# A change to a kernel

A Trainium2 kernel in raw Bass. Each change is traced through the code before it is run; then its result is given, and at the end why.

## The inputs

From the reference program:

~~~python
kernel_name = 'mk_sandwich_d1_jaxref_r8_60c4e7'
~~~

The reference program's inputs, by name, type and shape:

~~~text
L0_attn_x: float32 [2, 1024, 128]
L0_attn_Wq: float32 [128, 1024]
L0_attn_Wk: float32 [128, 1024]
L0_attn_Wv: float32 [128, 1024]
L0_attn_Wo: float32 [1024, 128]
L0_attn_bo: float32 [128]
L0_attn_rel_pos_bias: float32 [16, 128]
L0_ffn_Wfc_s: float32 [128, 512]
L0_ffn_bfc_s: float32 [512]
L0_ffn_Wproj_s: float32 [512, 128]
L0_ffn_bproj_s: float32 [128]
L0_ffn_Wr: float32 [128, 8]
L0_ffn_Wfc: float32 [8, 128, 512]
L0_ffn_bfc: float32 [8, 512]
L0_ffn_Wproj: float32 [8, 512, 128]
L0_ffn_bproj: float32 [8, 128]
~~~

## The kernel

This version passes the check below. Parts that the changes do not touch are left out, as marked.

~~~python
from contextlib import ExitStack
import concourse.bass as bass
from concourse import mybir
def transformer_block(
    nc: bass.Bass,
    x: bass.AP,
    Wqk: bass.AP,
    Wv: bass.AP,
    Wo2: bass.AP,
    bo: bass.AP,
    rel_steps: bass.AP,
    layer_bias: bass.AP,
    Wfc_s: bass.AP,
    Wproj_s: bass.AP,
    Wr: bass.AP,
    Wfc: bass.AP,
    Wproj: bass.AP,
    out: bass.AP,
):
    f32 = mybir.dt.float32
    f32r = mybir.dt.float32r
    ALU = mybir.AluOpType
    ACT = mybir.ActivationFunctionType
    AX = mybir.AxisListType.X
    P = 128
    B, T, D = x.shape
    H = rel_steps.shape[1]
    HD = Wv.shape[1]
    DH = HD // H
    PAIRS = H // 2
    NB = B * T // P
    QB = T // P
    HI_BY_ACT = 3
    S = B * QB
    CH = 4
    W = CH * P
    NC = QB // CH
    E = Wr.shape[1]
    NE = E + 1
    HID = Wfc_s.shape[1]
    HB = HID // P
    NCH = NB // CH
    EPS = 1e-5
    MASKED = 1e30
    SCALE = -1.0 / DH
    NORMS = ([(0, CH * c) for c in range(NCH)] + [(n, QB * b) for b in range(B) for n in (1, 2)]
# ... lines 47 to 49 left out
    LAG_PE = 2
    LAG_ACT = 2
    LAG_DVE = 2
    GROUPS = [1 if i < CH else 2 for i in range(QB)]
    G_UNIT = sum(GROUPS)
    G_HEAD = B * G_UNIT
    def group_of(s, g):
        return (s // QB) * G_UNIT + sum(GROUPS[: s % QB]) + g
    PV_SLOT = {}
    WO_SLOT = {}
    PV0 = [7, 8, 9, 9]
    PV1 = [11, 11, 12, 12, 12, 13, 13, 13]
    WO = [12, 15]
    SUM = [10, 14]
    INV = [5, 9]
    SUM_SLOT = {QB * b + SUM[c]: (b, c) for b in range(B) for c in range(NC)}
    INV_SLOT = {QB * b + INV[c]: (b, c) for b in range(B) for c in range(NC)}
    QK = [0, 1]
    for _b in range(B):
        for _c, _pv in enumerate((PV0, PV1)):
            for _s in sorted(set(_pv)):
                PV_SLOT[QB * _b + _s] = (_b, _c, _pv.index(_s), len(_pv) - _pv[::-1].index(_s))
            WO_SLOT[QB * _b + WO[_c]] = (_b, _c)
    QK_SLOT = {QK[0]: (0, 1, 0), QK[1]: (0, 1, 1), QB + QK[0]: (1, 0, 0), QB + QK[1]: (1, 0, 1)}
    TAIL = max(WO_SLOT) + 1
    def shared_uses(odd):
        wo = [(t % S, "wo", 0, b, c) for t, (b, c) in WO_SLOT.items() if (t < S) == odd]
        uses = sorted([(t, "qk", n, b, half) for t, (n, b, half) in QK_SLOT.items()] + wo)
        assert len({u[0] for u in uses}) == len(uses)
        return uses
    def half_of(odd):
        return slice(DH, P) if odd else slice(0, DH)
    def in_order(engine, iteration):
        iteration(0, 0, False)
        with engine.Fori(1, PAIRS) as m:
            iteration(m * 2 - 1, m, True)
            iteration(m * 2, m, False)
        iteration(H - 1, PAIRS, True)
    def own_and_carried(slots, s, h, odd=None):
        found = []
        if s + S in slots and not (isinstance(h, int) and h == 0) and odd is not True:
            found.append((h - 1, True, *slots[s + S]))
        if s in slots and odd is not False:
            found.append((h, False, *slots[s]))
        return found
    v_dram = nc.dram_tensor("v_scratch", (B * T, HD), f32, kind="Internal").ap()
    inv_dram = nc.dram_tensor("inv_scratch", (B * NC, W), f32, kind="Internal").ap()
    gate_dram = nc.dram_tensor("gate_scratch", (E, B * T), f32, kind="Internal").ap()
    ctx = ExitStack()
    with ctx:
        def sb(name, shape, dt=f32):
            return ctx.enter_context(nc.sbuf_tensor(name, shape, dt))
        def pb(name, shape):
            return ctx.enter_context(nc.psum_tensor(name, shape, f32))
        def sem(name):
            return ctx.enter_context(nc.semaphore(name))
        x_sb = sb("x_sb", [P, NB, D])
        normed = sb("normed", [P, NB, D])
# ... lines 108 to 121 left out
        v_hl = [sb(f"v_hl{b}", [P, QB, 2 * DH], f32r) for b in range(B)]
        probs = [sb(f"probs{r}", [P, T]) for r in range(4)]
        pT_hi = [sb(f"pT_hi{c}", [P, CH * (c + 1), W], f32r) for c in range(NC)]
        pT_lo = [sb(f"pT_lo{c}", [P, CH * (c + 1), W], f32r) for c in range(NC)]
        qk_raw = [sb(f"qk_raw{i}", [P, W]) for i in range(NC)]
        o_pair = [[sb(f"o_pair{b}{c}", [P, W]) for c in range(NC)] for b in range(B)]
        inv_all = [[sb(f"inv_all{b}{c}", [P, W]) for c in range(NC)] for b in range(B)]
        row_min = sb("row_min", [P, S])
        row_sum = sb("row_sum", [P, S])
        row_inv = sb("row_inv", [P, S])
        ident = sb("ident", [P, P])
        bo_all = sb("bo_all", [P, D])
        stats = sb("stats", [P, NB, 6])
# ... lines 135 to 167 left out
        shift = sb("shift", [P, NB])
        score_ps = pb("score_ps", [P, 2 * T])
        trans_ps = [pb(f"trans_ps{r}", [P, W]) for r in range(2)]
        out_ps = pb("out_ps", [P, W])
        shared_ps = pb("shared_ps", [P, W])
        banks = [score_ps[:, r * W:(r + 1) * W] for r in range(4)]
        moe_out = [shared_ps[:], out_ps[:], banks[0], banks[1]]
        def scores_at(i):
            return P if i == CH else 0
        def scores_of(i):
            return score_ps[:, i * W:(i + 1) * W] if i < CH else score_ps[:, (i % 2) * T + scores_at(i):(i % 2 + 1) * T]
        def scores_before(i):
            banks_of = lambda j: {j} if j < CH else {2 * (j % 2), 2 * (j % 2) + 1}
            return max(j for j in range(i - QB, i) if banks_of(j % QB) & banks_of(i)) + 1
        act_passed = sem("act_passed")
        dve_passed = sem("dve_passed")
# ... lines 184 to 229 left out
        pT_hi_ready = sem("pT_hi_ready")
        pT_ready = sem("pT_ready")
        inv_ready = sem("inv_ready")
        oT_psum = sem("oT_psum")
        far_used = sem("far_used")
        o_copied = sem("o_copied")
        o_summed = sem("o_summed")
        o_ready = sem("o_ready")
        inv_stored = sem("inv_stored")
        inv_loaded = [[sem(f"inv_loaded{b}{c}") for c in range(NC)] for b in range(B)]
        qk_raw_ready = sem("qk_raw_ready")
        sp_passed = sem("sp_passed")
        wo_psum = sem("wo_psum")
        moe_w_loaded = [sem(f"moe_w_loaded{i}") for i in range(2)]
        wfc_hi_done = sem("wfc_hi_done")
# ... lines 245 to 271 left out
        def _(sp):
            def load_x(c):
                sp.dma_start(x_sb[:, CH * c:CH * (c + 1), :],
                             x_blocks[:, CH * c:CH * (c + 1), :]).then_inc(x_loaded[c], 16)
# ... lines 276 to 285 left out
            def store_v(t):
                sp.wait_ge(v_evac_act, t + 1)
                sp.wait_ge(v_evac_dve, t + 1)
                sp.dma_start(v_dram[t * P:(t + 1) * P, :], probs[t % 4][:]).then_inc(v_stored[t % 4], 16)
            def load_v(h, b):
                src = bass.AP(v_dram.tensor, h * DH + b * T * HD, [[HD, P], [P * HD, QB], [1, DH]])
                sp.dma_start(v_raw[b][:], src).then_inc(v_loaded[b], 16)
            def place_q(h, b):
                sp.wait_ge(qk_lo, h * (2 * B) + 2 * b + 2)
                for part in range(2):
                    sp.dma_start(q_hl[b][part * DH:(part + 1) * DH, :].bitcast(f32),
                                 k_hl[b][0:DH, part, :].bitcast(f32)).then_inc(q_copied[b], 16)
            def place_k(h, b):
                sp.wait_ge(q_copied[b], h * 32 + 32)
                sp.dma_start(k_hl[b][0:DH, :, :].bitcast(f32), k_hl[b][DH:P, :, :].bitcast(f32))\
                  .then_inc(k_copied[b], 16)
            def store_inv(h, b, c):
                u = h * (B * NC) + b * NC + c
                sp.wait_ge(inv_ready, u + 1)
                if not (isinstance(h, int) and h == 0):
                    sp.sem_inc(sp_passed, 1)
                    sp.wait_ge(inv_loaded[b][c], h * 16)
                rows = slice(QB * b + CH * c, QB * b + CH * (c + 1))
                sp.dma_start(bass.AP(inv_dram.tensor, (b * NC + c) * W, [[1, P], [P, CH]]), row_inv[:, rows],
                             allow_slow_non_contiguous=True).then_inc(inv_stored, 16)
            def load_inv(h, b, c, m, odd):
                if not odd and (b, c) != (1, 1) and not (isinstance(h, int) and h == 0):
                    sp.wait_ge(o_ready, (m - 1) * (B * NC) + (b * NC + c + 1 if b == 0 else B * NC))
                    sp.sem_inc(sp_passed, 1)
                sp.wait_ge(inv_stored, (h * (B * NC) + b * NC + c) * 16 + 16)
                sp.dma_start(inv_all[b][c][half_of(odd), :],
                             bass.AP(inv_dram.tensor, (b * NC + c) * W, [[0, DH], [1, W]])).then_inc(inv_loaded[b][c], 16)
            def iteration(h, m, odd):
                first, last = isinstance(h, int) and h == 0, isinstance(h, int) and h == H - 1
                if not first:
                    sp.wait_ge(v_ready, h * B)
                load_v(h, 1)
                if not first:
                    store_inv(h - 1, 1, 1)
                    load_inv(h - 1, 1, 1, m, not odd)
                place_q(h, 1)
                place_k(h, 1)
                store_inv(h, 0, 0)
                load_inv(h, 0, 0, m, odd)
                if not last:
                    sp.wait_ge(v_ready, h * B + 1)
                    load_v(h + 1, 0)
                store_inv(h, 0, 1)
                load_inv(h, 0, 1, m, odd)
                if not last:
                    place_q(h + 1, 0)
                    place_k(h + 1, 0)
                store_inv(h, 1, 0)
                load_inv(h, 1, 0, m, odd)
            for t in range(NB):
                store_v(t)
                if t == 5:
                    place_q(0, 0)
                if t == 7:
                    place_k(0, 0)
            for r in range(4):
                sp.wait_ge(v_stored[r], 16 * (NB // 4))
            load_v(0, 0)
            in_order(sp, iteration)
            store_inv(H - 1, 1, 1)
            load_inv(H - 1, 1, 1, PAIRS, True)
            def load_expert(i, wf, wp):
                sp.dma_start(wfc_raw[i], wf).then_inc(moe_w_loaded[i], 16)
                sp.dma_start(wproj_raw[i], wp).then_inc(moe_w_loaded[i], 16)
            sp.wait_ge(v_ready, (H - 1) * B + 1)
            sp.wait_ge(min_ready, (H - 1) * S + QB)
# ... lines 357 to 360 left out
            def expert_src(e):
                return (bass.AP(Wfc.tensor, (e - 1) * (D * HID), [[HID, P], [1, HID]]),
                        bass.AP(Wproj.tensor, (e - 1) * (D * HID), [[D, P], [P * D, HB], [1, D]]))
            def reload(e, i):
                sp.wait_ge(wproj_ready, e - 1)
                load_expert(i, *expert_src(e))
            def load_gates(e, i):
                if not (isinstance(e, int) and e <= 2):
                    sp.wait_ge(gated_ready, (e - 1) * NCH)
                sp.dma_start(gate_rows[i], bass.AP(gate_dram.tensor, (e - 1) * (B * T), [[0, P], [1, B * T]]))\
                  .then_inc(gates_loaded[i], 16)
# ... lines 372 to 383 left out
            for c in range(NCH):
                sp.wait_ge(result_ready, c + 1)
                sp.dma_start(out_blocks[:, CH * c:CH * (c + 1), :],
                             normed[:, CH * c:CH * (c + 1), :]).then_inc(result_stored, 16)
            sp.wait_ge(result_stored, 16 * NCH)
        @block.gpsimd
        def _(pool):
            own = [0]
            def then_wait(ins):
                own[0] += 1
                ins.then_inc(pool_done, 1)
                pool.wait_ge(pool_done, own[0])
            then_wait(pool.memset(ident[:], 0.0))
            pool.affine_select(out=ident[:], in_=ident[:], compare_op=ALU.not_equal, fill=1.0, base=0,
                               pattern=[[-1, P]], channel_multiplier=1).then_inc(ident_ready, 1)
            def root(n, lo, hi):
                pool.wait_ge(var_ready, norms_to(n, lo))
                pool.tensor_tensor(rstd[:, lo:hi], var_eps[:, lo:hi], minus_half[:, lo:hi], ALU.pow).then_inc(root_ready, 1)
            def split_wqk(h):
                pool.sem_inc(pool_passed, 1)
                pool.tensor_copy(wqk_hi, wqk[:, h, :]).then_inc(wqk_hi_done, 1)
                pool.wait_ge(wqk_hi_done, h + 1)
                pool.sem_inc(pool_passed, 1)
                pool.tensor_tensor(wqk_lo, wqk[:, h, :], wqk_hi, ALU.subtract).then_inc(wqk_ready, 1)
            def shape_bias(h):
                then_wait(pool.tensor_scalar(bias_all[:, h, :], bias_all[:, h, :], far[:, h:h + 1], SCALE,
                                             ALU.subtract, ALU.mult))
                near = bias_all[:, h, P:2 * P]
                then_wait(pool.affine_select(out=near, in_=near, compare_op=ALU.is_ge, fill=MASKED, base=0,
                                             pattern=[[-1, P]], channel_multiplier=1))
            def take_bias(h, b):
                pool.sem_inc(pool_passed, 1)
                pool.tensor_copy(bias_b[b][:, T - 2 * P:T], bias_all[:, h, :]).then_inc(bias_ready, 1)
            def zero_pads():
                for c in range(NC):
                    for part in (pT_hi, pT_lo):
                        zero = part[c][:, CH * c + CH - 1, (CH - 2) * P:(CH - 1) * P]
                        pool.tensor_scalar(zero, ident[:], 0.0, None, ALU.mult).then_inc(zeros_ready, 1)
            def split_v(h, b):
                n = h * B + b
                pool.wait_ge(v_loaded[b], h * 16 + 16)
                pool.sem_inc(pool_passed, 1)
                pool.tensor_copy(v_hl[b][:, :, 0:DH], v_raw[b][:]).then_inc(v_hi_done, 1)
                pool.wait_ge(v_hi_done, n + 1)
                pool.tensor_tensor(v_hl[b][:, :, DH:2 * DH], v_raw[b][:], v_hl[b][:, :, 0:DH],
                                   ALU.subtract).then_inc(v_ready, 1)
# ... lines 430 to 441 left out
            def normalise_pair(m, b, c):
                pool.wait_ge(inv_loaded[b][c], m * 32)
                pool.sem_inc(pool_passed, 1)
                pool.wait_ge(o_summed, (m * 2 - 1) * (B * NC) + b * NC + c + 1)
                pool.sem_inc(pool_passed, 1)
                pool.tensor_tensor(o_pair[b][c][:], o_pair[b][c][:], inv_all[b][c][:], ALU.mult).then_inc(o_ready, 1)
            def slot(h, s, carried, last, m, odd):
                for _, _, b, c in own_and_carried(SUM_SLOT, s, h, odd):
                    normalise_pair(m, b, c)
                if s in QK_SLOT:
                    nxt, b, half = QK_SLOT[s]
                    if not (nxt and last):
                        split_qk(h + nxt, b, half)
                if s == 1:
                    if carried:
                        pool.wait_ge(min_ready, h * S)
                    take_bias(h, 1)
                if s == 5:
                    pool.wait_ge(qk_psum, h * (2 * B) + 2 * B)
                    if not last:
                        split_wqk(h + 1)
                    if carried:
                        pool.wait_ge(oT_psum, h * (B * NC))
                    split_v(h, 1)
                if s == 0 and not carried:
                    pool.wait_ge(bias_loaded[1], 16)
                    then_wait(pool.tensor_copy(far[:, 1:H], bias_all[:, 1:H, 0]))
                elif not carried:
                    shape_bias(s)
                if s in (2, QB - 1) and not carried:
                    b = s // (QB - 1)
                    pool.wait_ge(bo_loaded, 16)
                    pool.tensor_copy(acc[:, QB * b:QB * (b + 1), :],
                                     bo_all[:].unsqueeze(1).broadcast_to([P, QB, D])).then_inc(acc_started, 1)
                if s == QB and not last:
                    pool.wait_ge(min_ready, h * S + QB)
                    take_bias(h + 1, 0)
                if s == QB + 5 and not last:
                    pool.wait_ge(oT_psum, h * (B * NC) + NC)
                    split_v(h + 1, 0)
# ... lines 482 to 499 left out
            def iteration(h, m, odd):
                for s in range(S):
                    slot(h, s, not (isinstance(h, int) and h == 0), isinstance(h, int) and h == H - 1, m, odd)
            in_order(pool, iteration)
            def split_wfc(e, i):
                pool.wait_ge(moe_w_loaded[i], (e - i) * 16 + 32)
                if not (isinstance(e, int) and e < 2):
                    pool.wait_ge(fc_psum, (e - 1) * (NCH * HB))
                pool.sem_inc(pool_passed, 1)
                pool.tensor_copy(wfc_hi[i], wfc_raw[i]).then_inc(wfc_hi_done, 1)
                pool.wait_ge(wfc_hi_done, e + 1)
                pool.tensor_tensor(wfc_lo[i], wfc_raw[i], wfc_hi[i], ALU.subtract).then_inc(wfc_ready, 1)
            def split_wproj(e, i):
                if not (isinstance(e, int) and e < 2):
                    pool.wait_ge(moe_psum, (e - 1) * NCH)
                pool.sem_inc(pool_passed, 1)
                pool.tensor_copy(wproj_hi[i], wproj_raw[i]).then_inc(wproj_hi_done, 1)
                pool.wait_ge(wproj_hi_done, e + 1)
                pool.tensor_tensor(wproj_lo[i], wproj_raw[i], wproj_hi[i], ALU.subtract).then_inc(wproj_ready, 1)
            def add_expert(e, c):
                pool.wait_ge(gated_ready, e * NCH + c + 1)
                if not (isinstance(e, int) and e == 1):
                    pool.wait_ge(moe_added, (e - 2) * NCH + c + 1)
                cols = slice(c * W, (c + 1) * W)
                pool.sem_inc(pool_passed, 1)
                pool.tensor_tensor(acc_T[:, cols], acc_T[:, cols], gated[c % 2][:], ALU.add).then_inc(moe_added, 1)
            def expert(e, i):
                split_wfc(e + 1, i)
                add_expert(e, 0)
                split_wproj(e + 1, i)
                for c in range(1, NCH):
                    add_expert(e, c)
# ... lines 532 to 557 left out
        def _(act):
            act.dma_start(wv[:], Wv).then_inc(wv_loaded, 16)
            act.dma_start(bo_all[:], bass.AP(bo.tensor, 0, [[0, P], [1, D]])).then_inc(bo_loaded, 16)
            def nT_evac(n, c):
                act.wait_ge(nT_psum, n * NCH + c + 1)
                act.activation(nT_hi[:, c * W:(c + 1) * W], trans_ps[c % 2][:], ACT.Copy)\
                   .then_inc(nT_hi_ready, 1)
            def evacuate_qk(h, b, half):
                act.wait_ge(qk_psum, h * (2 * B) + 2 * b + half + 1)
                if not (isinstance(h, int) and h == 0 and b == 0):
                    act.wait_ge(qk_lo, h * (2 * B) + 2 * b + half + 1 - NC)
                act.activation(qk_raw[half][:], shared_ps[:], ACT.Copy).then_inc(qk_raw_ready, 1)
            def copy_v(t):
                act.wait_ge(v_psum, 2 * t + 1)
                if t >= 4:
                    act.wait_ge(v_stored[t % 4], 16 * (t // 4))
                act.activation(probs[t % 4][:, 0:W], banks[(2 * t) % 4], ACT.Copy).then_inc(v_evac_act, 1)
            act.wait_ge(ident_ready, 1)
            act.activation(warm[:], ident[:, 0:1], ACT.Exp)
            act.wait_ge(wv_loaded, 16)
            act.activation(wv_hi, wv[:], ACT.Copy).then_inc(wv_hi_done, 1)
            nT_evac(0, 0)
            nT_evac(0, 1)
            act.wait_ge(wqk_loaded, 16)
            act.activation(wqk[:, :, 0:DH], wqk[:, :, 0:DH], ACT.Copy, scale=SCALE).then_inc(wqk_scaled, 1)
            copy_v(0)
            copy_v(1)
# ... lines 585 to 594 left out
            def exp(h, s):
                n = P * (s % QB + 1)
                if isinstance(h, int) and h == 0 and s < 4:
                    act.wait_ge(v_stored[s], 16 * (NB // 4))
                act.wait_ge(min_ready, h * S + s + 1)
                act.activation(probs[s % 4][:, 0:n], scores_of(s % QB)[:, 0:n], ACT.Exp,
                               bias=row_min[:, s:s + 1], scale=-1.0,
                               accum_out=row_sum[:, s:s + 1]).then_inc(probs_ready, 1)
            def split_hi(h, s):
                b, i = divmod(s, QB)
                c, q = divmod(i, CH)
                u = h * (B * NC) + b * NC + c
                used = not (isinstance(u, int) and u < NC)
                if c == 0 and q == 0 and used:
                    act.wait_ge(oT_psum, u - (NC - 1))
                for g in range(GROUPS[i]):
                    if c and used and (q == 0 or g):
                        if g and q == CH - 1:
                            act.wait_ge(oT_psum, u - (NC - 1))
                        else:
                            act.wait_ge(far_used, (h * B + b - 1) * CH + (q + 2 if g else 1))
                    k = group_of(s, g)
                    m = min(CH, i + 1 - CH * g)
                    act.wait_ge(pT_psum, h * G_HEAD + k + 1)
                    act.activation(pT_hi[c][:, CH * g:CH * g + m, q * P:(q + 1) * P],
                                   trans_ps[k % 2][:, 0:m * P].rearrange("p (m q) -> p m q", q=P),
                                   ACT.Copy).then_inc(pT_hi_ready, 1)
            def copy_other(h, b, c, j0, j1, m, odd):
                if j1 < CH * (c + 1):
                    return
                if not odd and (b, c) == (0, 0) and not (isinstance(h, int) and h == 0):
                    act.wait_ge(wo_psum, m * (B * NC))
                    act.sem_inc(act_passed, 1)
                act.wait_ge(oT_psum, h * (B * NC) + b * NC + c + 1)
                act.activation(o_pair[b][c][half_of(odd), :], out_ps[half_of(not odd), :], ACT.Copy).then_inc(o_copied, 1)
            def slot(h, s, carried, last, m, odd):
                if s >= LAG_ACT:
                    split_hi(h, s - LAG_ACT)
                elif carried:
                    split_hi(h - 1, s - LAG_ACT + S)
                for n, before, *part in own_and_carried(PV_SLOT, s, h):
                    copy_other(n, *part, m, odd != before)
                exp(h, s)
                if s in QK_SLOT:
                    nxt, b, half = QK_SLOT[s]
                    if not (nxt and last):
                        evacuate_qk(h + nxt, b, half)
            def iteration(h, m, odd):
                for s in range(S):
                    slot(h, s, not (isinstance(h, int) and h == 0), isinstance(h, int) and h == H - 1, m, odd)
            in_order(act, iteration)
            def normalise_moe_in(b):
                act.wait_ge(offset_ready, b + 1)
                for t in range(QB * b, QB * (b + 1)):
                    act.activation(normed[:, t, :], x_sb[:, t, :], ACT.Identity, bias=offset[:, t:t + 1],
                                   scale=rstd[:, t:t + 1]).then_inc(moe_in_ready, 1)
            for s in range(S, TAIL):
                if s - LAG_ACT < S:
                    split_hi(H - 1, s - LAG_ACT)
                if s in PV_SLOT:
                    copy_other(H - 1, *PV_SLOT[s], PAIRS, True)
            normalise_moe_in(0)
            for c in range(NC):
                nT_evac(1, c)
            def hidden_units(e, c):
                def high(k):
                    act.wait_ge(hidden_ready, e * (NCH * HB) + c * HB + k + 1)
                    if k == 0 and not (isinstance(e, int) and e == 0 and c < 2):
                        act.wait_ge(moe_psum, e * NCH + c - 1)
                    act.sem_inc(act_passed, 1)
                    act.activation(hidden_hi[c % 2][k], hidden[c % 2][k], ACT.Copy).then_inc(hidden_hi_act, 1)
                for k in range(HB):
                    act.wait_ge(fc_psum, e * (NCH * HB) + c * HB + k + 1)
# ... lines 668 to 670 left out
                    act.activation(hidden[c % 2][k], banks[k], ACT.Gelu_apprx_tanh,
                                   bias=layer_bias_T[:, bass.ds(e * HB + k, 1)]).then_inc(hidden_ready, 1)
                    if 0 < k <= HI_BY_ACT:
                        high(k - 1)
# ... lines 675 to 695 left out
        def _(dve):
            own = [0]
            def then_wait(ins):
                own[0] += 1
                ins.then_inc(dve_done, 1)
                dve.wait_ge(dve_done, own[0])
            def moments(src, lo, hi, first=0):
                for t in range(lo, hi):
                    last = dve.bn_stats(stats[:, t, :], src[:, t - first, :])
                then_wait(last)
                for t in range(lo, hi):
                    last = dve.bn_aggr(mv[:, t, :], stats[:, t, :])
                then_wait(last)
                dve.tensor_scalar(var_eps[:, lo:hi], mv[:, lo:hi, 1], EPS, None, ALU.add).then_inc(var_ready, 1)
            def inverse_std(n, lo, hi):
                dve.wait_ge(root_ready, norms_to(n, lo))
                r, v, t = rstd[:, lo:hi], var_eps[:, lo:hi], newton[:, lo:hi]
                then_wait(dve.tensor_tensor(t, r, r, ALU.mult))
                then_wait(dve.scalar_tensor_tensor(out=t, in0=t, scalar=-0.5, in1=v, op0=ALU.mult, op1=ALU.mult))
                then_wait(dve.scalar_tensor_tensor(out=r, in0=t, scalar=1.5, in1=r, op0=ALU.add, op1=ALU.mult))
            def normalise(dst, src, lo, hi, first=0):
                for t in range(lo, hi):
                    last = dve.tensor_scalar(dst[:, t, :], src[:, t - first, :], mv[:, t, 0:1], rstd[:, t:t + 1],
                                             ALU.subtract, ALU.mult)
                return last
            def nT_evac(n, c):
                dve.wait_ge(nT_hi_ready, n * NCH + c + 1)
                dve.tensor_tensor(nT_lo[:, c * W:(c + 1) * W], trans_ps[c % 2][:],
                                  nT_hi[:, c * W:(c + 1) * W], ALU.subtract).then_inc(nT_ready, 1)
            def copy_v(t):
                dve.wait_ge(v_psum, 2 * t + 2)
                if t >= 4:
                    dve.wait_ge(v_stored[t % 4], 16 * (t // 4))
                dve.tensor_copy(probs[t % 4][:, W:2 * W], banks[(2 * t + 1) % 4]).then_inc(v_evac_dve, 1)
            for c in range(NCH):
                dve.wait_ge(x_loaded[c], 16)
                moments(x_sb, CH * c, CH * (c + 1))
                inverse_std(0, CH * c, CH * (c + 1))
                normalise(normed, x_sb, CH * c, CH * (c + 1)).then_inc(normed_ready, 1)
                if c == 0:
                    dve.wait_ge(wv_hi_done, 1)
# ... lines 737 to 760 left out
            def split_lo(h, s):
                b, i = divmod(s, QB)
                c, q = divmod(i, CH)
                for g in range(GROUPS[i]):
                    k = group_of(s, g)
                    m = min(CH, i + 1 - CH * g)
                    dst = (slice(None), slice(CH * g, CH * g + m), slice(q * P, (q + 1) * P))
                    dve.wait_ge(pT_hi_ready, h * G_HEAD + k + 1)
                    dve.tensor_tensor(pT_lo[c][dst], trans_ps[k % 2][:, 0:m * P].rearrange("p (m q) -> p m q", q=P),
                                      pT_hi[c][dst], ALU.subtract).then_inc(pT_ready, 1)
            def invert_sums(h, b, c):
                u = h * (B * NC) + b * NC + c
                rows = slice(QB * b + CH * c, QB * b + CH * (c + 1))
                if not (isinstance(h, int) and h == 0):
                    dve.wait_ge(inv_stored, (u - B * NC) * 16 + 16)
                dve.wait_ge(probs_ready, h * S + QB * b + CH * c + CH)
                dve.reciprocal(row_inv[:, rows], row_sum[:, rows]).then_inc(inv_ready, 1)
            def sum_halves(h, b, c, odd):
                dve.wait_ge(o_copied, h * (B * NC) + b * NC + c + 1)
                own_half = o_pair[b][c][half_of(odd), :]
                dve.sem_inc(dve_passed, 1)
                dve.tensor_tensor(own_half, out_ps[half_of(odd), :], own_half, ALU.add).then_inc(o_summed, 1)
            def add_pair(m, b, c):
                n = (m - 1) * (B * NC) + b * NC + c
                if isinstance(n, int) and n == 0:
                    dve.wait_ge(acc_started, B)
                dve.wait_ge(wo_psum, n + 1)
                blocks = acc[:, QB * b + CH * c:QB * b + CH * (c + 1), :]
                dve.sem_inc(dve_passed, 1)
                dve.tensor_tensor(blocks, shared_ps[:].rearrange("p (t d) -> p t d", d=D), blocks, ALU.add)\
                   .then_inc(acc_added, 1)
            def slot(h, s, carried, last, m, odd):
                row_minimum(h, s)
                for n, before, b, c in own_and_carried(SUM_SLOT, s, h):
                    sum_halves(n, b, c, odd != before)
                if s >= LAG_DVE:
                    split_lo(h, s - LAG_DVE)
                elif carried:
                    split_lo(h - 1, s - LAG_DVE + S)
                for n, _, b, c in own_and_carried(INV_SLOT, s, h):
                    invert_sums(n, b, c)
                for _, _, b, c in own_and_carried(WO_SLOT, s, h, odd):
                    add_pair(m, b, c)
            def iteration(h, m, odd):
                for s in range(S):
                    slot(h, s, not (isinstance(h, int) and h == 0), isinstance(h, int) and h == H - 1, m, odd)
            in_order(dve, iteration)
            def add_normed(b):
                lo, hi = QB * b, QB * (b + 1)
                inverse_std(1, lo, hi)
                dve.tensor_tensor(shift[:, lo:hi], mv[:, lo:hi, 0], rstd[:, lo:hi], ALU.mult)
                for t in range(lo, hi):
                    last = dve.scalar_tensor_tensor(out=x_sb[:, t, :], in0=acc[:, t, :],
                                                    scalar=rstd[:, t:t + 1], in1=x_sb[:, t, :],
                                                    op0=ALU.mult, op1=ALU.add)
                then_wait(last)
                moments(x_sb, lo, hi)
            def scale_and_offset(n, lo, hi):
                inverse_std(n, lo, hi)
                dve.scalar_tensor_tensor(out=offset[:, lo:hi], in0=mv[:, lo:hi, 0], scalar=-1.0,
                                         in1=rstd[:, lo:hi], op0=ALU.mult, op1=ALU.mult).then_inc(offset_ready, 1)
            for s in range(S, TAIL):
# ... lines 823 to 828 left out
                if s == S + LAG_DVE - 1:
                    dve.wait_ge(acc_added, (PAIRS - 1) * B * NC + NC)
                    moments(acc, 0, QB)
                if s in WO_SLOT:
# ... lines 833 to 835 left out
            scale_and_offset(2, 0, QB)
            dve.wait_ge(acc_added, PAIRS * B * NC)
            moments(acc, QB, NB)
            for c in range(NC):
# ... lines 840 to 884 left out
            then_wait(dve.tensor_tensor(logit[:], parts[:, :, 0, :], logit[:], ALU.add))
            then_wait(dve.tensor_reduce(top[0][:], logit[:], AX, ALU.max))
            dve.tensor_tensor(logit[:], logit[:], each(top[0][:]), ALU.subtract).then_inc(logit_ready, 1)
            dve.wait_ge(exp_ready, 1)
            prefer = order[:].unsqueeze(1).broadcast_to([P, NB, E])
            for i in range(2):
                then_wait(dve.tensor_reduce(top[i][:], rank[:], AX, ALU.max))
                then_wait(dve.tensor_tensor(pick[i][:], rank[:], each(top[i][:]), ALU.is_equal))
                then_wait(dve.tensor_tensor(pick[i][:], pick[i][:], prefer, ALU.mult))
                then_wait(dve.tensor_reduce(first[:], pick[i][:], AX, ALU.max))
                then_wait(dve.tensor_tensor(pick[i][:], pick[i][:], each(first[:]), ALU.is_equal))
                if i == 0:
# ... lines 897 to 915 left out
            def expert(e, i, before):
                for c in range(NCH):
                    split_hidden(e, c)
                    if c:
                        gate_expert(e, c - 1, i)
                    else:
                        gate_expert(before, NCH - 1, 1 - i)
# ... lines 923 to 926 left out
            def out_moments(c):
                dve.wait_ge(moe_out_psum, c + 1)
                moments(moe_out[c].rearrange("p (t d) -> p t d", d=D), CH * c, CH * (c + 1), CH * c)
            def add_x(c):
                lo, hi = CH * c, CH * (c + 1)
                dve.wait_ge(out_normed, c + 1)
                dve.tensor_tensor(normed[:, lo:hi, :], normed[:, lo:hi, :], x_sb[:, lo:hi, :], ALU.add)\
                   .then_inc(result_ready, 1)
# ... lines 935 to 951 left out
        def _(pe):
            def three(dst, w_hi, w_lo, m_hi, m_lo, start=True, stop=True):
                pe.matmul(dst, w_hi, m_hi, start=start, stop=False)
                pe.matmul(dst, w_hi, m_lo, start=False, stop=False)
                return pe.matmul(dst, w_lo, m_hi, start=False, stop=stop)
            def transposes(n, c):
                if n:
                    pe.wait_ge(moe_in_ready, CH * (c + 1))
                else:
                    pe.wait_ge(normed_ready, c + 1)
                if n or c >= 2:
                    pe.wait_ge(nT_ready, n * NCH + c - 1)
                for j in range(CH):
                    last = pe.transpose(trans_ps[c % 2][:, j * P:(j + 1) * P], normed[:, CH * c + j, :], ident[:])
                last.then_inc(nT_psum, 1)
            def project_qk(h, b, half):
                pe.wait_ge(wqk_ready, h + 1)
                cols = slice(b * T + half * W, b * T + (half + 1) * W)
                three(shared_ps[:], wqk_hi, wqk_lo, nT_hi[:, cols], nT_lo[:, cols]).then_inc(qk_psum, 1)
            pe.wait_ge(ident_ready, 1)
            def values_of_all(t):
# ... lines 973 to 976 left out
                for half in range(2):
                    if t >= 2:
                        pe.wait_ge(v_evac_act if half == 0 else v_evac_dve, t - 1)
                    cols, rows = slice(half * W, (half + 1) * W), slice(t * P, (t + 1) * P)
                    three(banks[(2 * t + half) % 4], nT_hi[:, rows], nT_lo[:, rows],
# ... lines 982 to 1012 left out
            def scores(h, s):
# ... lines 1014 to 1019 left out
                n = P * max(i + 1, 2)
                at = 0
                for end in [n] if n <= W else [W - scores_at(i), n]:
                    for part in range(2):
                        last = pe.matmul(scores_of(i)[:, at:end], q, k_hl[b][:, part, at:end],
                                         start=part == 0, stop=part == 1)
                    at = end
                last.then_inc(scores_ready, 1)
            def transpose_probs(h, s, g):
                i = s % QB
                k = group_of(s, g)
                if g == 0:
                    pe.wait_ge(probs_ready, h * S + s + 1)
                if not (isinstance(h, int) and h == 0 and k < 2):
                    pe.wait_ge(pT_ready, h * G_HEAD + k - 1)
                for j in range(CH * g, min(CH * (g + 1), i + 1)):
                    o = (j - CH * g) * P
                    last = pe.transpose(trans_ps[k % 2][:, o:o + P], probs[s % 4][:, j * P:(j + 1) * P], ident[:])
                last.then_inc(pT_psum, 1)
            def values(h, b, c, j0, j1):
                u = h * (B * NC) + b * NC + c
                nk = CH * (c + 1)
                if j0 == 0:
                    pe.wait_ge(pT_ready, h * G_HEAD + group_of(QB * b + CH * c + CH - 1, c) + 1)
                    if c == 0:
                        pe.wait_ge(v_ready, h * B + b + 1)
                    if isinstance(u, int) and u == 0:
                        pe.wait_ge(zeros_ready, 2 * NC)
                    else:
                        pe.wait_ge(o_summed, u)
                for j in range(j0, j1):
                    q0 = min(max(0, j - CH * c), CH - 2) * P
                    for part in (pT_hi, pT_lo):
                        last = pe.matmul(out_ps[:, q0:W], v_hl[b][:, j, :], part[c][:, j, q0:W],
                                         start=j == 0 and part is pT_hi, stop=j == nk - 1 and part is pT_lo)
                    if c and CH - 1 <= j < nk - 1:
                        last.then_inc(far_used, 1)
                if j1 == nk:
                    last.then_inc(oT_psum, 1)
            def project_out(m, b, c, j0, j1):
                if isinstance(m, int) and m == 1 and (b, c, j0) == (0, 0, 0):
                    pe.wait_ge(wo_loaded, 16)
                if j0 == 0:
                    pe.wait_ge(o_ready, (m - 1) * (B * NC) + b * NC + c + 1)
                for j in range(j0, j1):
                    last = pe.matmul(shared_ps[:, j * P:(j + 1) * P], o_pair[b][c][:, j * P:(j + 1) * P],
                                     wo[:, m - 1, :], start=True, stop=True)
                if j1 == CH:
                    last.then_inc(wo_psum, 1)
            def fillers(h, s, last, m, odd):
                pieces = []
                for n, _, b, c, j0, j1 in own_and_carried(PV_SLOT, s, h):
                    pieces += [lambda n=n, b=b, c=c, j=j: values(n, b, c, j, j + 1) for j in range(j0, j1)]
                for _, _, b, c in own_and_carried(WO_SLOT, s, h, odd):
                    pieces.append(lambda b=b, c=c: (wait_shared(h, s, last, m, odd), project_out(m, b, c, 0, 2)))
                    pieces.append(lambda b=b, c=c: project_out(m, b, c, 2, CH))
                if s in QK_SLOT:
                    nxt, b, half = QK_SLOT[s]
                    if not (nxt and last):
                        pieces.append(lambda: (wait_shared(h, s, last, m, odd), project_qk(h + nxt, b, half)))
                return pieces
            def slot(h, s, carried, last, m, odd):
                scores(h, s)
                pieces = fillers(h, s, last, m, odd)
                n, t = (h, s - LAG_PE) if s >= LAG_PE else (h - 1, s - LAG_PE + S)
                if s >= LAG_PE or carried:
                    for g in range(GROUPS[t % QB]):
                        transpose_probs(n, t, g)
                        if pieces:
                            pieces.pop(0)()
                for piece in pieces:
                    piece()
            def iteration(h, m, odd):
                for s in range(S):
                    slot(h, s, not (isinstance(h, int) and h == 0), isinstance(h, int) and h == H - 1, m, odd)
# ... lines 1095 to 1097 left out
            for s in range(S, TAIL):
                if s - LAG_PE < S:
                    for g in range(GROUPS[(s - LAG_PE) % QB]):
                        transpose_probs(H - 1, s - LAG_PE, g)
                if s in PV_SLOT:
                    values(H - 1, *PV_SLOT[s])
                if s in WO_SLOT:
                    pe.wait_ge(acc_added, (PAIRS - 1) * B * NC + WO_SLOT[s][0] * NC + WO_SLOT[s][1])
                    project_out(PAIRS, *WO_SLOT[s], 0, CH)
            def logits():
                pe.wait_ge(wr_ready, 1)
                pe.wait_ge(nT_ready, 2 * NCH)
                for t in range(NB):
                    for part in (nT_hi, nT_lo):
                        last = pe.matmul(out_ps[:, 2 * E * t:2 * E * t + 4 * DH], part[:, t * P:(t + 1) * P],
                                         wqk_hl[:], start=part is nT_hi, stop=part is nT_lo)
                last.then_inc(logit_psum, 1)
            def hidden_units(e, c, i):
                for k in range(HB):
                    if not (isinstance(e, int) and e == 0 and c == 0):
                        pe.wait_ge(hidden_ready, e * (NCH * HB) + (c - 1) * HB + k + 1)
                    ws, ts = slice(k * P, (k + 1) * P), slice(c * W, (c + 1) * W)
                    three(banks[k], wfc_hi[i][:, ws], wfc_lo[i][:, ws], nT_hi[:, ts], nT_lo[:, ts])\
                        .then_inc(fc_psum, 1)
            def second_layer(e, c, i):
                pe.wait_ge(hidden_lo_ready, e * (NCH * HB) + c * HB + HB)
                if c == 0:
                    pe.wait_ge(wproj_ready, e + 1)
                if not (isinstance(e, int) and e == 0 and c < 2):
                    pe.wait_ge(gated_ready, e * NCH + c - 1)
                for k in range(HB):
                    last = three(trans_ps[c % 2][:], wproj_hi[i][:, k, :], wproj_lo[i][:, k, :],
                                 hidden_hi[c % 2][k], hidden_lo[c % 2][k], start=k == 0, stop=k == HB - 1)
                last.then_inc(moe_psum, 1)
            def expert(e, i, before):
                pe.wait_ge(wfc_ready, e + 1)
                for c in range(NCH):
                    hidden_units(e, c, i)
                    if c:
                        second_layer(e, c - 1, i)
                    else:
                        second_layer(before, NCH - 1, 1 - i)
            def transpose_gates():
                pe.wait_ge(gate_ready, 1)
                for c in range(NCH):
                    last = pe.transpose(out_ps[0:CH * E, c * P:(c + 1) * P],
                                        gate[:, CH * c:CH * (c + 1), :].rearrange("p j e -> p (j e)"), ident[:])
                last.then_inc(gate_T_psum, 1)
            for c in range(NC):
                transposes(1, c)
            pe.wait_ge(acc_added, PAIRS * B * NC)
            pe.wait_ge(wfc_ready, 1)
            for c in range(NC):
# ... lines 1151 to 1165 left out
            def transpose_out(c):
                pe.wait_ge(moe_added, (NE - 2) * NCH + c + 1)
                for j in range(CH):
                    t = CH * c + j
                    last = pe.transpose(moe_out[c][:, j * P:(j + 1) * P],
                                        acc_T[:, t * P:(t + 1) * P], ident[:])
                last.then_inc(moe_out_psum, 1)
# ... lines 1173 to 1185 left out
_INS = ["x", "Wqk", "Wv", "Wo2", "bo", "rel_steps", "layer_bias", "Wfc_s", "Wproj_s", "Wr", "Wfc", "Wproj"]
def kernel(**inputs):
# ... lines 1188 to 1204 left out
    for name in _INS:
        a = _np.ascontiguousarray(g[name])
        arrays[f"in_{name}"] = a
        args.append(nc.dram_tensor(f"in_{name}", a.shape, _mybir.dt.from_np(a.dtype), kind="ExternalInput").ap())
    shape = g["x"].shape
    args.append(nc.dram_tensor("out_0", shape, _mybir.dt.float32, kind="ExternalOutput").ap())
# ... lines 1211 to 1214 left out
~~~

## The check

Each version is built for the chip and then run in the instruction-level simulator with its race detector on. The run must end, and the outputs must be finite and agree with the reference within bounds. A version can fail by a data race, a semaphore race, a deadlock, NaN or inf, wrong values, a read of memory that it has not written, or a refusal by the build. The simulator fills memory that was never written with NaN and refuses most reads of bytes that still belong to an earlier tile. The race detector takes semaphore waits and drains, with what follows from them, as order. Queue order serves between TensorE's matmuls and transposes, except in the row-tile case below; on another engine it does not order a compute instruction's write after an earlier compute instruction's read, whatever the distance. It also counts as data races, when nothing orders them, two engines on one PSUM bank and 32-partition quadrant, reads included; two matmuls from different row tiles of one tiling mode into one bank and quadrant; and two Pool instructions in which different Q7 cores both read or both write the same 16 partitions, the cores being counted from each operand's start partition. A wait on an engine's compute instruction covers its earlier compute instructions. Most reads of SBUF or PSUM bytes last written under another tensor's name are refused, padding included.

## Change 1, to the kernel above

~~~diff
--- before.py
+++ after.py
@@ -61,8 +61,10 @@
     PV1 = [11, 11, 12, 12, 12, 13, 13, 13]
     WO = [12, 15]
     SUM = [10, 14]
-    INV = [5, 9]
+    INV = [4, 8]
+    TURN = [6, 10]
     SUM_SLOT = {QB * b + SUM[c]: (b, c) for b in range(B) for c in range(NC)}
+    TURN_SLOT = {QB * b + TURN[c]: (b, c) for b in range(B) for c in range(NC)}
     INV_SLOT = {QB * b + INV[c]: (b, c) for b in range(B) for c in range(NC)}
     QK = [0, 1]
     for _b in range(B):
@@ -125,6 +127,7 @@
         pT_lo = [sb(f"pT_lo{c}", [P, CH * (c + 1), W], f32r) for c in range(NC)]
         qk_raw = [sb(f"qk_raw{i}", [P, W]) for i in range(NC)]
         o_pair = [[sb(f"o_pair{b}{c}", [P, W]) for c in range(NC)] for b in range(B)]
+        inv_row = normed[0:CH, NB - B * NC:NB, :]
         inv_all = [[sb(f"inv_all{b}{c}", [P, W]) for c in range(NC)] for b in range(B)]
         row_min = sb("row_min", [P, S])
         row_sum = sb("row_sum", [P, S])
@@ -171,6 +174,8 @@
         out_ps = pb("out_ps", [P, W])
         shared_ps = pb("shared_ps", [P, W])
         banks = [score_ps[:, r * W:(r + 1) * W] for r in range(4)]
+        def turned(bank):
+            return trans_ps[bank][0:CH, P:2 * P]
         moe_out = [shared_ps[:], out_ps[:], banks[0], banks[1]]
         def scores_at(i):
             return P if i == CH else 0
@@ -235,7 +240,9 @@
         o_copied = sem("o_copied")
         o_summed = sem("o_summed")
         o_ready = sem("o_ready")
-        inv_stored = sem("inv_stored")
+        inv_stored = [[sem(f"inv_stored{b}{c}") for c in range(NC)] for b in range(B)]
+        inv_psum = sem("inv_psum")
+        inv_evac = sem("inv_evac")
         inv_loaded = [[sem(f"inv_loaded{b}{c}") for c in range(NC)] for b in range(B)]
         qk_raw_ready = sem("qk_raw_ready")
         sp_passed = sem("sp_passed")
@@ -300,43 +307,42 @@
                 sp.dma_start(k_hl[b][0:DH, :, :].bitcast(f32), k_hl[b][DH:P, :, :].bitcast(f32))\
                   .then_inc(k_copied[b], 16)
             def store_inv(h, b, c):
-                u = h * (B * NC) + b * NC + c
-                sp.wait_ge(inv_ready, u + 1)
+                sp.wait_ge(inv_evac, h * (B * NC) + b * NC + c + 1)
                 if not (isinstance(h, int) and h == 0):
                     sp.sem_inc(sp_passed, 1)
                     sp.wait_ge(inv_loaded[b][c], h * 16)
-                rows = slice(QB * b + CH * c, QB * b + CH * (c + 1))
-                sp.dma_start(bass.AP(inv_dram.tensor, (b * NC + c) * W, [[1, P], [P, CH]]), row_inv[:, rows],
-                             allow_slow_non_contiguous=True).then_inc(inv_stored, 16)
+                sp.dma_start(bass.AP(inv_dram.tensor, (b * NC + c) * W, [[P, CH], [1, P]]),
+                             inv_row[:, b * NC + c, :]).then_inc(inv_stored[b][c], 16)
             def load_inv(h, b, c, m, odd):
-                if not odd and (b, c) != (1, 1) and not (isinstance(h, int) and h == 0):
-                    sp.wait_ge(o_ready, (m - 1) * (B * NC) + (b * NC + c + 1 if b == 0 else B * NC))
+                if not odd and b == 0 and not (isinstance(h, int) and h == 0):
+                    sp.wait_ge(o_ready, (m - 1) * (B * NC) + (c + 1 if c == 0 else B * NC))
                     sp.sem_inc(sp_passed, 1)
-                sp.wait_ge(inv_stored, (h * (B * NC) + b * NC + c) * 16 + 16)
+                sp.wait_ge(inv_stored[b][c], h * 16 + 16)
                 sp.dma_start(inv_all[b][c][half_of(odd), :],
                              bass.AP(inv_dram.tensor, (b * NC + c) * W, [[0, DH], [1, W]])).then_inc(inv_loaded[b][c], 16)
             def iteration(h, m, odd):
                 first, last = isinstance(h, int) and h == 0, isinstance(h, int) and h == H - 1
                 if not first:
+                    load_inv(h - 1, 1, 0, m, not odd)
                     sp.wait_ge(v_ready, h * B)
                 load_v(h, 1)
+                place_q(h, 1)
                 if not first:
                     store_inv(h - 1, 1, 1)
                     load_inv(h - 1, 1, 1, m, not odd)
-                place_q(h, 1)
                 place_k(h, 1)
-                store_inv(h, 0, 0)
-                load_inv(h, 0, 0, m, odd)
                 if not last:
                     sp.wait_ge(v_ready, h * B + 1)
                     load_v(h + 1, 0)
+                store_inv(h, 0, 0)
+                load_inv(h, 0, 0, m, odd)
                 store_inv(h, 0, 1)
+                if not last:
+                    place_q(h + 1, 0)
                 load_inv(h, 0, 1, m, odd)
                 if not last:
-                    place_q(h + 1, 0)
                     place_k(h + 1, 0)
                 store_inv(h, 1, 0)
-                load_inv(h, 1, 0, m, odd)
             for t in range(NB):
                 store_v(t)
                 if t == 5:
@@ -347,6 +353,7 @@
                 sp.wait_ge(v_stored[r], 16 * (NB // 4))
             load_v(0, 0)
             in_order(sp, iteration)
+            load_inv(H - 1, 1, 0, PAIRS, True)
             store_inv(H - 1, 1, 1)
             load_inv(H - 1, 1, 1, PAIRS, True)
             def load_expert(i, wf, wp):
@@ -600,7 +607,7 @@
                 act.activation(probs[s % 4][:, 0:n], scores_of(s % QB)[:, 0:n], ACT.Exp,
                                bias=row_min[:, s:s + 1], scale=-1.0,
                                accum_out=row_sum[:, s:s + 1]).then_inc(probs_ready, 1)
-            def split_hi(h, s):
+            def split_hi(h, s, at):
                 b, i = divmod(s, QB)
                 c, q = divmod(i, CH)
                 u = h * (B * NC) + b * NC + c
@@ -616,6 +623,10 @@
                     k = group_of(s, g)
                     m = min(CH, i + 1 - CH * g)
                     act.wait_ge(pT_psum, h * G_HEAD + k + 1)
+                    if g == GROUPS[i] - 1 and at < S:
+                        for n, _, ib, ic in own_and_carried(TURN_SLOT, at, h if at == s + LAG_ACT else h + 1):
+                            act.sem_inc(act_passed, 1)
+                            copy_inv(n, ib, ic, k % 2)
                     act.activation(pT_hi[c][:, CH * g:CH * g + m, q * P:(q + 1) * P],
                                    trans_ps[k % 2][:, 0:m * P].rearrange("p (m q) -> p m q", q=P),
                                    ACT.Copy).then_inc(pT_hi_ready, 1)
@@ -627,11 +638,16 @@
                     act.sem_inc(act_passed, 1)
                 act.wait_ge(oT_psum, h * (B * NC) + b * NC + c + 1)
                 act.activation(o_pair[b][c][half_of(odd), :], out_ps[half_of(not odd), :], ACT.Copy).then_inc(o_copied, 1)
+            def copy_inv(h, b, c, bank):
+                if not (isinstance(h, int) and h == 0):
+                    act.wait_ge(inv_stored[b][c], h * 16)
+                    act.sem_inc(act_passed, 1)
+                act.activation(inv_row[:, b * NC + c, :], turned(bank), ACT.Copy).then_inc(inv_evac, 1)
             def slot(h, s, carried, last, m, odd):
                 if s >= LAG_ACT:
-                    split_hi(h, s - LAG_ACT)
+                    split_hi(h, s - LAG_ACT, s)
                 elif carried:
-                    split_hi(h - 1, s - LAG_ACT + S)
+                    split_hi(h - 1, s - LAG_ACT + S, s)
                 for n, before, *part in own_and_carried(PV_SLOT, s, h):
                     copy_other(n, *part, m, odd != before)
                 exp(h, s)
@@ -650,9 +666,12 @@
                                    scale=rstd[:, t:t + 1]).then_inc(moe_in_ready, 1)
             for s in range(S, TAIL):
                 if s - LAG_ACT < S:
-                    split_hi(H - 1, s - LAG_ACT)
+                    split_hi(H - 1, s - LAG_ACT, s)
                 if s in PV_SLOT:
                     copy_other(H - 1, *PV_SLOT[s], PAIRS, True)
+                if s == max(TURN_SLOT):
+                    act.wait_ge(inv_psum, 1)
+                    copy_inv(H - 1, *TURN_SLOT[s], G_HEAD % 2)
             normalise_moe_in(0)
             for c in range(NC):
                 nT_evac(1, c)
@@ -772,7 +791,8 @@
                 u = h * (B * NC) + b * NC + c
                 rows = slice(QB * b + CH * c, QB * b + CH * (c + 1))
                 if not (isinstance(h, int) and h == 0):
-                    dve.wait_ge(inv_stored, (u - B * NC) * 16 + 16)
+                    dve.wait_ge(inv_evac, u - B * NC + 1)
+                    dve.sem_inc(dve_passed, 1)
                 dve.wait_ge(probs_ready, h * S + QB * b + CH * c + CH)
                 dve.reciprocal(row_inv[:, rows], row_sum[:, rows]).then_inc(inv_ready, 1)
             def sum_halves(h, b, c, odd):
@@ -1025,13 +1045,20 @@
                                          start=part == 0, stop=part == 1)
                     at = end
                 last.then_inc(scores_ready, 1)
-            def transpose_probs(h, s, g):
+            def turn_inv(h, b, c, bank):
+                pe.wait_ge(inv_ready, h * (B * NC) + b * NC + c + 1)
+                t = QB * b + CH * c
+                return pe.transpose(turned(bank), row_inv[:, t:t + CH], ident[:])
+            def transpose_probs(h, s, g, turns=()):
                 i = s % QB
                 k = group_of(s, g)
                 if g == 0:
                     pe.wait_ge(probs_ready, h * S + s + 1)
                 if not (isinstance(h, int) and h == 0 and k < 2):
                     pe.wait_ge(pT_ready, h * G_HEAD + k - 1)
+                if g == GROUPS[i] - 1:
+                    for n, _, b, c in turns:
+                        turn_inv(n, b, c, k % 2)
                 for j in range(CH * g, min(CH * (g + 1), i + 1)):
                     o = (j - CH * g) * P
                     last = pe.transpose(trans_ps[k % 2][:, o:o + P], probs[s % 4][:, j * P:(j + 1) * P], ident[:])
@@ -1084,7 +1111,7 @@
                 n, t = (h, s - LAG_PE) if s >= LAG_PE else (h - 1, s - LAG_PE + S)
                 if s >= LAG_PE or carried:
                     for g in range(GROUPS[t % QB]):
-                        transpose_probs(n, t, g)
+                        transpose_probs(n, t, g, own_and_carried(TURN_SLOT, s, h))
                         if pieces:
                             pieces.pop(0)()
                 for piece in pieces:
@@ -1101,6 +1128,9 @@
                         transpose_probs(H - 1, s - LAG_PE, g)
                 if s in PV_SLOT:
                     values(H - 1, *PV_SLOT[s])
+                if s == max(TURN_SLOT):
+                    pe.wait_ge(pT_ready, H * G_HEAD - 1)
+                    turn_inv(H - 1, *TURN_SLOT[s], G_HEAD % 2).then_inc(inv_psum, 1)
                 if s in WO_SLOT:
                     pe.wait_ge(acc_added, (PAIRS - 1) * B * NC + WO_SLOT[s][0] * NC + WO_SLOT[s][1])
                     project_out(PAIRS, *WO_SLOT[s], 0, CH)
~~~

### Trace

1. Diff by hunk.
- Slots: INV 5,9 becomes 4,8. TURN_SLOT is new: 6→(0,0), 10→(0,1), 14→(1,0), 18→(1,1).
- `inv_row` is `normed[0:4, 12:16, :]`.
- `turned(bank)` is `trans_ps[bank][0:4, 128:256]`.
- Semaphores: `inv_stored` becomes four; `inv_psum` and `inv_evac` are new.
- SP: `store_inv` reads `inv_row`; the `o_ready` waits of `load_inv` change; `place_q`, `load_v` and load (1,0) move.
- ACT: `split_hi` gains `at`; `copy_inv` is new, with a tail copy.
- DVE: `invert_sums` waits on `inv_evac`.
- PE: `turn_inv` runs inside `transpose_probs`, plus a tail turn.

2. Constants: QB=8, S=16, CH=4, W=512, NC=2, DH=64, GROUPS=[1,1,1,1,2,2,2,2], G_HEAD=24, TAIL=24.

3. Does a probability transpose overwrite the turned block before ACT reads it? The turn is issued first, then blocks at `o=(j-CH*g)*P`, so the group must hold one block. Slot 6: t=4, last g=1, j=4 only, columns 0:128. Slot 10: t=8, i=0, j=0 only. Slot 14: t=12, i=4, g=1, one block. Carried slot 2: t=0, one block. Columns 128:256 survive in all four. ACT and DVE read `0:m*P` with m=1, so they never take the turned bytes as probabilities.

4. Do PE and ACT agree on head, unit and bank? PE calls `own_and_carried(TURN_SLOT, s, h)` and uses it at `g == GROUPS[i] - 1`. ACT passes `at=s`; for at≥2, `at == s + LAG_ACT` holds and h is the same. At at=0,1 ACT uses h+1, but neither 0, 1, 16 nor 17 is a TURN slot. At slot 2 both give (h-1,1,1); head 0 gives none. Bank is `k % 2` on both. Tail slots 16,17 fail `at < S`, and PE's tail call passes no turns. These match.

5. PSUM order in the bank. The turn comes after `pe.wait_ge(pT_ready, h * G_HEAD + k - 1)`, so group k-2 was read by ACT and DVE. ACT copies after `act.wait_ge(pT_psum, ...)`, and that increment sits on a later PE transpose; PE matmuls complete in program order. DVE reads the bank only after `pT_hi_ready`, which ACT raises after `copy_inv`. Group k+2 waits for `pT_ready` k+1. One engine holds the bank at a time.

6. Tail turn: `pT_ready >= H*G_HEAD-1` covers group 22, the last user of bank 0; group 23 is in bank 1. ACT waits `inv_psum` 1. `transposes(1,0)` then writes bank 0 after `moe_in_ready`, which ACT raises after the copy. Ordered.

7. Operands: `row_inv[:, t:t+4]` is [128,4], giving [4,128] fp32 at partition 0. PE writes PSUM, ACT reads PSUM and writes SBUF; both are legal. A transpose with its start clears only written bits, and no accumulation is open in `trans_ps` here.

8. Data layout: `inv_row[q, u, p]` holds the inverse of query 128q+p. `[[P, CH], [1, P]]` puts it at 128q+p; the old pattern put row_inv[p,q] at p+128q. The values agree.

9. `row_inv` reuse: the reciprocal for u waits `inv_evac >= u-3`, i.e. unit u-4 evacuated, hence turned. The first turn waits `inv_ready` u+1. INV at 4 waits `probs_ready` h*16+4, which is exp(3), already issued; 8 waits exp(7); slot 16 waits exp(15). Head h+1's exp overwrites `row_sum` only after `min_ready` of that slot, issued on DVE after the reciprocal. Closed for rows 0:4 through 12:16.

10. `inv_row` reuse. `copy_inv` waits `inv_stored[b][c] >= h*16`; head 3 needs 48, three stores. The store waits `inv_evac` 4h+2b+c+1, and ACT evacuates in that order. Each semaphore has one DMA in flight, so a partial count cannot fill in. That matters because two DMAs sharing one semaphore can satisfy a count early (the Trainium skill, DMA: Bandwidth & Descriptors).

11. Who else touches `normed[:,12:16]`? DVE writes it at the start and PE transposes it; the matching ACT evacuations are partly in omitted lines. Afterwards `normalise_moe_in` for b=1 writes it. Its `offset_ready` follows `acc_added` PAIRS*4, hence `wo_psum`, `o_ready`, `inv_loaded[1][1]` and the finished store. That chain orders it. Whether lines 108 to 121 place another view over `normed` is not shown, and `row_minimum` is partly omitted.

12. DRAM row: the store waits `inv_loaded[b][c] >= h*16`, all prior loads. For (1,0), load h-1 now opens iteration h, before store (h,1,0). The load waits `inv_stored[b][c] >= h*16+16`. Both directions hold.

13. Removed wait: even-head load (1,0) no longer waits `o_ready`. Is `inv_all[1][0]` free? In even iteration h=2m, load (0,1) waits (m-1)*4+4, the whole of pair m. Loads (1,0) and (1,1) of that head are issued in iteration h+1, later on SP. With m=1, h=2: the wait is 4, and pair 1's (1,1) is normalised at Pool slot 6. Odd halves follow even ones. Head 0 has no earlier reader.

14. `place_q(h,1)` lost its predecessor, the wait in `store_inv(h-1,1,1)`. It overwrites `q_hl[1]`, read by scores(h-1,8..15). Its remaining wait is `qk_lo >= 4h+4`, which needs `qk_psum` of PE slot 1 in head h, issued after scores(h-1,15). `split_qk` is partly omitted, but ACT's `evacuate_qk` waits `qk_psum` and the split consumes its result. `place_q(h+1,0)` needs the projection at slot 9, after scores(h,7). Both safe. `load_v` keeps its `v_ready` waits.

15. Deadlock? SP in iteration h: `place_q(h,1)` needs Pool slot 1; store (h-1,1,1) needs ACT slot 2; `place_k(h,1)` serves scores at slot 8; load_v(h+1,0) serves Pool slot 13; store (0,0) needs ACT slot 6; its load serves Pool slot 10; store (0,1) needs ACT slot 10; place_q(h+1,0) needs slot 9; load (0,1) needs Pool slot 6 and serves Pool slot 14. Store (1,0) needs ACT slot 14; load (1,0) serves Pool slot 2 of the next even head, load (1,1) its slot 6. Each need precedes what it serves.

16. PE slot 6 waits on DVE slot 4, slot 2 on DVE slot 0, whose exp(15) is in ACT slot 15. `copy_inv` waits for stores one head old. In the tail, PE slot 18 needs the DVE inversion (omitted lines) and `pT_ready` from slot 17; the load then serves Pool's `normalise_pair` of (1,1). No cycle appears.

17. Weighing: no fault was found. The riskiest new access is ACT's write of `inv_row` inside `normed`, closed against the store by `act.wait_ge(inv_stored[b][c], h * 16)`; the turned block in the shared bank is closed by the single-block groups. The residual risk is an unseen view over `normed`. The forecast is that the version should pass.

Verdict before the run: it passes the check (chance of passing: 83 in 100).

### Result

The version passed the check. It also gave the right result on a Trainium2 chip.

## Why change 1 passed

A near version failed with a data race:

~~~text
PsumBankConflict: PSUM bank conflict (core 0): DVE READ(score_ps) and the earlier PE WRITE(score_ps) both use PSUM bank 1, partitions 0-31, and nothing orders them: the earlier instruction is PE instruction #159 and engine DVE is only synchronized with PE instructions through #154.
Prior Instruction I-4269 :  PE Matmult wait:S[inv_ready]>=1 out=[dt.float32@score_ps_set+896:[[2048, 4], [1, 128]]] in=[dt.float32@ident_set:[[128, 128], [1, 128]], dt.float32@row_inv_set:[[16, 128], [1, 4]]] start_tensor_calc=True stop_tensor_calc=True is_transpose=True tile_size=(128, 32) tile_position=(0, 0)  update:S[inv_psum]++1
[cut]
~~~

From that version to this one (the hunks that bear on the fault; 2 others are left out):

~~~diff
--- before.py
+++ after.py
@@ -175,5 +175,6 @@
         shared_ps = pb("shared_ps", [P, W])
         banks = [score_ps[:, r * W:(r + 1) * W] for r in range(4)]
-        inv_ps = score_ps[0:CH, T - P:T]
+        def turned(bank):
+            return trans_ps[bank][0:CH, P:2 * P]
         moe_out = [shared_ps[:], out_ps[:], banks[0], banks[1]]
         def scores_at(i):
@@ -623,4 +624,8 @@
                     m = min(CH, i + 1 - CH * g)
                     act.wait_ge(pT_psum, h * G_HEAD + k + 1)
+                    if g == GROUPS[i] - 1 and at < S:
+                        for n, _, ib, ic in own_and_carried(TURN_SLOT, at, h if at == s + LAG_ACT else h + 1):
+                            act.sem_inc(act_passed, 1)
+                            copy_inv(n, ib, ic, k % 2)
                     act.activation(pT_hi[c][:, CH * g:CH * g + m, q * P:(q + 1) * P],
                                    trans_ps[k % 2][:, 0:m * P].rearrange("p (m q) -> p m q", q=P),
@@ -634,20 +639,17 @@
                 act.wait_ge(oT_psum, h * (B * NC) + b * NC + c + 1)
                 act.activation(o_pair[b][c][half_of(odd), :], out_ps[half_of(not odd), :], ACT.Copy).then_inc(o_copied, 1)
-            def copy_inv(h, b, c):
+            def copy_inv(h, b, c, bank):
                 if not (isinstance(h, int) and h == 0):
                     act.wait_ge(inv_stored[b][c], h * 16)
                     act.sem_inc(act_passed, 1)
-                act.wait_ge(inv_psum, h * (B * NC) + b * NC + c + 1)
-                act.activation(inv_row[:, b * NC + c, :], inv_ps, ACT.Copy).then_inc(inv_evac, 1)
+                act.activation(inv_row[:, b * NC + c, :], turned(bank), ACT.Copy).then_inc(inv_evac, 1)
             def slot(h, s, carried, last, m, odd):
                 if s >= LAG_ACT:
-                    split_hi(h, s - LAG_ACT)
+                    split_hi(h, s - LAG_ACT, s)
                 elif carried:
-                    split_hi(h - 1, s - LAG_ACT + S)
+                    split_hi(h - 1, s - LAG_ACT + S, s)
                 for n, before, *part in own_and_carried(PV_SLOT, s, h):
                     copy_other(n, *part, m, odd != before)
                 exp(h, s)
-                for n, _, b, c in own_and_carried(TURN_SLOT, s, h):
-                    copy_inv(n, b, c)
                 if s in QK_SLOT:
                     nxt, b, half = QK_SLOT[s]
@@ -665,9 +667,10 @@
             for s in range(S, TAIL):
                 if s - LAG_ACT < S:
-                    split_hi(H - 1, s - LAG_ACT)
+                    split_hi(H - 1, s - LAG_ACT, s)
                 if s in PV_SLOT:
                     copy_other(H - 1, *PV_SLOT[s], PAIRS, True)
-                if s in TURN_SLOT:
-                    copy_inv(H - 1, *TURN_SLOT[s])
+                if s == max(TURN_SLOT):
+                    act.wait_ge(inv_psum, 1)
+                    copy_inv(H - 1, *TURN_SLOT[s], G_HEAD % 2)
             normalise_moe_in(0)
             for c in range(NC):
@@ -1043,5 +1046,9 @@
                     at = end
                 last.then_inc(scores_ready, 1)
-            def transpose_probs(h, s, g):
+            def turn_inv(h, b, c, bank):
+                pe.wait_ge(inv_ready, h * (B * NC) + b * NC + c + 1)
+                t = QB * b + CH * c
+                return pe.transpose(turned(bank), row_inv[:, t:t + CH], ident[:])
+            def transpose_probs(h, s, g, turns=()):
                 i = s % QB
                 k = group_of(s, g)
@@ -1050,4 +1057,7 @@
                 if not (isinstance(h, int) and h == 0 and k < 2):
                     pe.wait_ge(pT_ready, h * G_HEAD + k - 1)
+                if g == GROUPS[i] - 1:
+                    for n, _, b, c in turns:
+                        turn_inv(n, b, c, k % 2)
                 for j in range(CH * g, min(CH * (g + 1), i + 1)):
                     o = (j - CH * g) * P
@@ -1084,11 +1094,4 @@
                 if j1 == CH:
                     last.then_inc(wo_psum, 1)
-            def turn_inv(h, b, c):
-                u = h * (B * NC) + b * NC + c
-                pe.wait_ge(inv_ready, u + 1)
-                if not (isinstance(u, int) and u == 0):
-                    pe.wait_ge(inv_evac, u)
-                t = QB * b + CH * c
-                pe.transpose(inv_ps, row_inv[:, t:t + CH], ident[:]).then_inc(inv_psum, 1)
             def fillers(h, s, last, m, odd):
                 pieces = []
@@ -1109,8 +1112,5 @@
                 if s >= LAG_PE or carried:
                     for g in range(GROUPS[t % QB]):
-                        if g == GROUPS[t % QB] - 1:
-                            for k, _, b, c in own_and_carried(TURN_SLOT, s, h):
-                                turn_inv(k, b, c)
-                        transpose_probs(n, t, g)
+                        transpose_probs(n, t, g, own_and_carried(TURN_SLOT, s, h))
                         if pieces:
                             pieces.pop(0)()
@@ -1129,6 +1129,7 @@
                 if s in PV_SLOT:
                     values(H - 1, *PV_SLOT[s])
-                if s in TURN_SLOT:
-                    turn_inv(H - 1, *TURN_SLOT[s])
+                if s == max(TURN_SLOT):
+                    pe.wait_ge(pT_ready, H * G_HEAD - 1)
+                    turn_inv(H - 1, *TURN_SLOT[s], G_HEAD % 2).then_inc(inv_psum, 1)
                 if s in WO_SLOT:
                     pe.wait_ge(acc_added, (PAIRS - 1) * B * NC + WO_SLOT[s][0] * NC + WO_SLOT[s][1])
~~~

The easiest place to break is the PSUM bank that receives the [4,128] turned inverses. In the near version it was `inv_ps = score_ps[0:CH, T - P:T]`, columns 896 to 1023, in bank 1. In slot 6 `scores(h, 6)` fills columns 0 to 895, in banks 0 and 1, and DVE then scans them. PE goes on to the turn, whose waits name `inv_ready` and, after the first, `inv_evac`, neither of which follows that scan. The message shows it: PE #159, waiting `inv_ready>=1` and writing at +896, against a DVE read of bank 1, with DVE synchronized only through #154. The read is likely `row_minimum` of slot 6. Disjoint columns do not help. The rule, in the message and in the Trainium skill's PSUM page, goes by bank and quadrant.

This version writes `trans_ps[bank][0:CH, P:2 * P]`, inside the group's own handshake. `pe.wait_ge(pT_ready, h * G_HEAD + k - 1)` precedes the turn, so ACT and DVE have left that bank. `act.wait_ge(pT_psum, ...)` precedes `copy_inv`, and DVE reads only after `pT_hi_ready`, raised after the copy. The last group of each turn slot holds one block, so columns 128 to 255 survive. The tail turn has its own `pT_ready` wait and `inv_psum`.

The trace in hindsight. The forecast was right. Steps 3 and 5 decided it: the single-block groups keep the turned columns, and `pT_ready`, `pT_psum` and `pT_hi_ready` pass the bank between engines. Step 6 does the same for the tail. Step 11 rested on left-out lines for other views over `normed` and the early evacuations, step 14 on `split_qk`, and step 16 on the tail inversion. For the simulated program the pass settles these three doubts, and the chip run gave the right result too.

To carry over. When an extra PE write is put into a PSUM bank and quadrant that other engines also read, check bank by bank that waits order it with every such reader: its own waits after the earlier ones, theirs after it; separate columns do not protect it. Placing it inside an existing handshake works if the group in that handshake leaves its columns alone and the copy out comes before the bank is passed on.
